# A change to a kernel

A Trainium2 kernel in raw Bass. Each change is traced through the code before it is run; then its result is given, and at the end why.

## The inputs

The reference program's inputs, by name, type and shape:

~~~text
x: float32 [6250, 256]
src: int32 [200000]
dst: int32 [200000]
edge_type_8: int32 [200000]
edge_weight1: float32 [200000, 1]
L0_gnn_weight: float32 [8, 256, 256]
L0_gnn_bias: float32 [256]
L1_gnn_Wq: float32 [256, 256]
L1_gnn_Wk: float32 [256, 256]
L1_gnn_Wv: float32 [256, 256]
L1_gnn_Wp: float32 [256, 256]
L1_gnn_bp: float32 [256]
L1_gnn_ln1_g: float32 [256]
L1_gnn_ln1_b: float32 [256]
L1_gnn_ln2_g: float32 [256]
L1_gnn_ln2_b: float32 [256]
L1_gnn_W1: float32 [256, 1024]
L1_gnn_b1: float32 [1024]
L1_gnn_W2: float32 [1024, 256]
L1_gnn_b2: float32 [256]
~~~

## The kernel

This version passes the check below. Parts that the changes do not touch are left out, as marked.

~~~python
from contextlib import ExitStack
import numpy as np
import concourse.bass as bass
from concourse import mybir
F32 = mybir.dt.float32
BF16 = mybir.dt.bfloat16
I32 = mybir.dt.int32
I16 = mybir.dt.int16
ALU = mybir.AluOpType
ACT = mybir.ActivationFunctionType
AX = mybir.AxisListType
P = 128
N, D, E = 6250, 256, 200000
REL, HEADS = 8, 8
HD = D // HEADS
FFN = 4 * D
FC = FFN // P
KC = D // P
LOG_P = 7
W = -(-N // P)
NP_ = W * P
JUNK = NP_ - 1
BLOCKS = 4
T = -(-E // (P * 16)) * 16
# ... lines 25 to 27 left out
RAW_G = -(-T // P)
WALK = T + W - 1
# ... lines 30 to 33 left out
AW = D + HEADS
CH = P // HEADS
# ... lines 36 to 38 left out
DST, SRC, WGT, REC = 0, 1, 2, 4
LOW = -1e30
EPS = 1e-5
SCALE = 1.0 / float(np.sqrt(HD))
class Count:
    def __init__(self, sem):
        self.sem = sem
    def done(self, e, i):
        e.wait_ge(self.sem, i + 1)
    def free(self, e, i, ring):
        if i >= ring:
            e.wait_ge(self.sem, i - ring + 1)
class Chain:
    def __init__(self, e, sem):
        self.e, self.sem, self.n = e, sem, 0
    def __call__(self, ins):
        self.upto(self.add(ins))
    def add(self, ins):
        ins.then_inc(self.sem, 1)
        self.n += 1
        return self.n
# ... lines 60 to 65 stand in the diff
        def sb(name, cols, dt=F32, rows=P):
            return ctx.enter_context(nc.sbuf_tensor(name, [rows, cols], dt))
        def sem(name):
            return ctx.enter_context(nc.semaphore(name))
# ... lines 70 to 74 left out
        x1_store = dram("x1_store", (NP_, D))
        edge_table = dram("edge_table", (T, P * REC))
        half_sorted = dram("half_sorted", (T, P * REC))
# ... lines 78 to 93 stand in the diff
        class Cut:
            def __init__(self, region):
                self.region, self.at = region, 0
            def __call__(self, cols, dt=F32):
                words = cols if dt in (F32, I32) else -(-cols // 2)
# ... lines 99 to 101 left out
                return piece if dt == F32 else piece.bitcast(dt)[:, 0:cols]
        cut = Cut(node_a)
        raw_i = {n: cut(RAW_G * P, I32) for n in ("src", "dst", "type")}
# ... lines 105 to 108 left out
        acc_w = node_a[:].rearrange("p (w d) -> p w d", w=W)
        cut = Cut(edge_s)
        win_c, loc_c, lo_c, hi_c, pos_c, q_c, c_c = (cut(T) for _ in range(7))
        int_c = cut(T, I32)
        cut = Cut(node_b)
        w0 = cut(KC * REL * D).rearrange("p (k r o) -> p k r o", k=KC, r=REL)
        xt_out = cut(2 * 4 * D).rearrange("p (s n) -> p s n", s=2)
        x_in = cut(3 * D).rearrange("p (s n) -> p s n", s=3)
# ... lines 117 to 125 left out
        cut = Cut(node_b)
# ... lines 127 to 137 left out
        cut = Cut(node_a)
# ... lines 139 to 141 left out
        cut = Cut(node_b)
# ... lines 143 to 146 left out
        cut = Cut(edge_s)
        wqkv = cut(KC * 3 * D).rearrange("p (k n) -> p k n", k=KC)
        bias0 = cut(D)
        x1t = cut(2 * D).rearrange("p (s k n) -> p s k n", s=2, k=KC)
        kv_out = cut(2 * 2 * D).rearrange("p (s n) -> p s n", s=2)
        cut = Cut(node_b)
        recs = cut(RAW_G * P * REC).rearrange("p (g e f) -> p g e f", g=RAW_G, e=P)
        u_row, w_row, wgt_i = cut(RAW_G * P), cut(RAW_G * P), cut(WALK)
        item_col, u_col, t_col = cut(RAW_G), cut(RAW_G), cut(RAW_G)
        u_int, t_int = cut(RAW_G, I32), cut(RAW_G, I32)
        item_row = edge_s[:, 0:WALK]
        cut = Cut(node_b)
# ... lines 159 to 161 left out
        parts = cut(2 * QUAD * HEADS).rearrange("p (s n) -> p s n", s=2)
        msgs = cut(2 * QUAD * AW).rearrange("p (s k n) -> p s k n", s=2, k=QUAD)
        cut = Cut(edge_s)
        wp = cut(KC * D).rearrange("p (k n) -> p k n", k=KC)
        w1 = cut(KC * FFN).rearrange("p (k n) -> p k n", k=KC)
# ... lines 167 to 177 stand in the diff
        same = node_b[:, CL // 2 + 300:CL // 2 + 556]
        row = [node_b[0:1, CL // 2 + 600 + 130 * i:CL // 2 + 600 + 130 * i + P] for i in range(12)]
        carry = node_b[:, CL // 2 + 2400:CL // 2 + 2402]
        score_v = edge_s[:].rearrange("p (j n) -> p j n", j=CJ)
        dst_x = node_b[:, CL // 2 + 2410:CL // 2 + 2410 + 512].rearrange("p (s n) -> p s n", s=2)
        class Windows:
            def __init__(self, e, name):
                self.e, self.regs = e, [e.alloc_register(f"{name}{k}") for k in range(2 * QUAD)]
            def load(self, q):
                r = self.regs[q % 2 * QUAD:(q % 2 + 1) * QUAD]
                self.e.reg_load(r, table[0:1, q * QUAD:(q + 1) * QUAD])
                return [self.e.snap(x, min_val=0, max_val=(W - 1) * AW) for x in r]
# ... lines 190 to 196 left out
        def phase(**parts):
            for n, todo in engines.items():
                todo.append(parts.get(n))
# ... lines 200 to 202 left out
        turned = [("src", raw_f["src"], c_c), ("row", raw_f["row"], pos_c)]
# ... lines 204 to 233 left out
        def make_consts(e):
# ... lines 235 to 247 left out
            e.sem_inc(s_consts, 1)
        def edges_float(e):
# ... lines 250 to 263 left out
            e.sem_inc(s_bad, 1)
# ... lines 265 to 288 left out
        def edges_cols(e):
            e.wait_ge(s_recz, 1)
            e.wait_ge(s_float, 3)
            for f, v in ((DST, raw_f["dst"]), (SRC, raw_f["src"]), (WGT, raw_w)):
                e.activation(rec[:, :, :, f], v.rearrange("p (g e) -> p g e", e=P), ACT.Copy).then_inc(s_rec, 1)
            for n, (v, g0) in enumerate(packs):
                e.wait_ge(s_turned, n + 1)
                cols = min(T - g0 * P, 512)
                to = turned[v][2]
                e.activation(to[:, g0 * P:g0 * P + cols], pb[:, n % 4, 0:cols], ACT.Copy).then_inc(s_cols, 1)
        phase(sync=load_edges, gpsimd=make_consts, vector=edges_float, tensor=edges_turn, scalar=edges_cols)
# ... lines 300 to 315 left out
        def order_rank(e):
            c = Chain(e, s_sv)
            for n, digits in enumerate(DIGITS):
# ... lines 319 to 328 left out
                e.sem_inc(s_digs, 1)
# ... lines 330 to 342 left out
                e.sem_inc(s_ranked, 1)
# ... lines 344 to 357 left out
        phase(sync=if_unsorted(order_io), vector=if_unsorted(order_rank), tensor=if_unsorted(order_count),
              gpsimd=if_unsorted(order_move))
        s_w0, s_x = sem("s_w0"), [sem("s_x0"), sem("s_x1")]
        s_xz, s_xtr, s_xtc, s_xm, s_xe = sem("s_xz"), sem("s_xtr"), sem("s_xtc"), sem("s_xm"), sem("s_xe")
# ... lines 362 to 367 left out
        def node_rows(w):
            return min(N - w * P, P)
        def x_slot(w):
            return 2 if w == W - 1 else w % 2
        def table_io(e):
            for k in range(KC):
                e.dma_start(w0[:, k, :, :], a["L0_gnn_weight"][:, k * P:(k + 1) * P, :].rearrange("r p o -> p r o"))\
                    .then_inc(s_w0, 16)
            def store(n):
                w, half = divmod(n, 2)
# ... lines 378 to 396 stand in the diff
                if w >= 1:
                    e.wait_ge(s_xtc, w)
                for k in range(KC):
                    ins = e.transpose(pb[:, 4, k * P:(k + 1) * P], x_in[:, x_slot(w), k * P:(k + 1) * P], ident[:])
                ins.then_inc(s_xtr, 1)
            turn(0)
            e.wait_ge(s_w0, 16 * KC)
            for w in range(W):
                if w + 1 < W:
                    turn(w + 1)
                e.wait_ge(s_xtc, w + 1)
                for half in range(2):
                    for q in range(2):
                        n = 4 * w + 2 * half + q
                        if n >= 4:
                            e.wait_ge(s_xe, n - 3)
                        for k in range(KC):
                            ins = e.matmul(pb[:, n % 4, :], x_t[:, w % 2, k, :],
# ... lines 415 to 424 stand in the diff
                if w >= 2:
                    e.wait_ge(s_xm, 4 * (w - 1))
                e.activation(x_t[:, w % 2, :, :], pb[:, 4, 0:D].rearrange("p (k n) -> p k n", k=KC), ACT.Copy)\
                    .then_inc(s_xtc, 1)
            turned_x(0)
            for w in range(W):
                if w + 1 < W:
                    turned_x(w + 1)
                for n in range(4 * w, 4 * w + 4):
# ... lines 434 to 437 left out
                    e.activation(xt_out[:, half % 2, (n % 2) * 512:(n % 2 + 1) * 512], pb[:, n % 4, :], ACT.Copy)\
# ... lines 439 to 444 left out
        def window_products(e):
            e.wait_ge(s_end, 1)
            for b in range(BLOCKS):
                ins = e.transpose(pb[:, 7, b * P:(b + 1) * P], end_t[:, b, :], ident[:])
            ins.then_inc(s_endt, 1)
            e.wait_ge(s_cmp, 1)
            for b in range(BLOCKS):
                if b >= 3:
                    e.wait_ge(s_win, b - 2)
                e.matmul(pb[0:1, 5 + b % 3, 0:BI], one_b, passed[:, b * BI:(b + 1) * BI], start=True, stop=True)\
                    .then_inc(s_endt, 1)
        def ranks(e):
            c = Chain(e, s_rank)
            e.memset(acc[:], 0.0).then_inc(s_accz, 1)
            e.memset(x_in[:, 2, :], 0.0).then_inc(s_xz, 1)
# ... lines 460 to 468 left out
            e.sem_inc(s_tot, 1)
# ... lines 470 to 481 left out
            e.sem_inc(s_end, 1)
            steps = [(b, w) for b in range(BLOCKS) for w in range(W)]
# ... lines 484 to 503 left out
            c.upto(taken[-1])
# ... lines 505 to 515 left out
            e.sem_inc(s_cmp, 1)
            for b in range(BLOCKS):
                e.wait_ge(s_endt, 2 + b)
# ... lines 519 to 525 stand in the diff
        hot, summed, added, opened, got = (Count(sem(n)) for n in (
            "s_hot", "s_summed", "s_added", "s_opened", "s_got"))
        ITEMS = BLOCKS * BI
# ... lines 529 to 532 left out
        def l0_gather(e):
            for i in range(ITEMS):
                b, u = divmod(i, BI)
                q, k = divmod(i, 4)
                if u == 0:
                    got.done(e, b)
                if k == 0 and q >= SUM_ROWS:
                    summed.done(e, (q - SUM_ROWS) * 4 + 3)
# ... lines 541 to 584 left out
        def l0_vector(e):
            win = Windows(e, "l0_win")
            at = {}
            def add(i):
                if i % QUAD == 0:
                    for k, w in enumerate(win.load(i // QUAD)):
                        at[i + k] = w
                summed.done(e, i)
                added.free(e, i, 1)
                to = acc[:, bass.ds(at[i], D)]
                e.tensor_tensor(to, to, pb[:, 3 + i % SUM_BANKS, 0:D], ALU.add).then_inc(added.sem, 1)
# ... lines 596 to 627 left out
        phase(scalar=l0_scalar, gpsimd=l0_gather, tensor=l0_tensor, vector=l0_vector)
        s_xall, s_wq, s_n1, s_stat, s_sq = sem("s_xall"), sem("s_wq"), sem("s_n1"), sem("s_stat"), sem("s_sq")
        s_norm, s_nt, s_ntc, s_qkv, s_qc, s_kvc = (sem(n) for n in (
# ... lines 631 to 633 left out
        x1 = node_b[:].rearrange("p (w d) -> p w d", w=W)
        def mid_io(e):
# ... lines 636 to 639 left out
            e.dma_start(x1[0:N - full_w * P, full_w, :], a["x"][full_w * P:N, :]).then_inc(s_xall, 16)
            e.dma_start(bias0, a["L0_gnn_bias"].rearrange("(a d) -> a d", a=1).to_broadcast([P, D]))\
                .then_inc(s_xall, 16)
            for n, name in enumerate(("L1_gnn_Wq", "L1_gnn_Wk", "L1_gnn_Wv")):
                e.dma_start(wqkv[:, :, n * D:(n + 1) * D], a[name].rearrange("(k p) n -> p k n", p=P))\
                    .then_inc(s_wq, 16)
            for w in range(W):
                e.wait_ge(s_norm, w + 1)
                e.dma_start(x1_store[w * P:(w + 1) * P, :], x1[:, w, :]).then_inc(s_x1st, 16)
# ... lines 649 to 652 left out
            e.wait_ge(s_kvst[0], 32 * (W - W // 2))
            e.wait_ge(s_kvst[1], 32 * (W // 2))
        def mid_vector(e):
# ... lines 656 to 710 stand in the diff
                e.activation(kv_out[:, w % 2, :], pb[:, 2 + w % 2, :], ACT.Copy).then_inc(s_kvc, 1)
        phase(sync=mid_io, vector=mid_vector, tensor=mid_tensor, scalar=mid_scalar)
        s_upad, s_uin, s_ucol, s_urow, s_tcol, s_trow = (sem(n) for n in (
# ... lines 714 to 716 left out
        def walk_io(e):
            e.wait_ge(s_upad, 1)
            last = edge_table[:, (P - 1) * REC + DST:(P - 1) * REC + DST + 1]
            g = T // P
            e.dma_start(u_col[:, 0:g].unsqueeze(2), last[0:g * P, :].rearrange("(g p) n -> p g n", p=P),
# ... lines 722 to 724 left out
        def walk_gather(e):
# ... lines 726 to 728 left out
            e.sem_inc(s_items, 1)
# ... lines 730 to 734 left out
        def walk_vector(e):
# ... lines 736 to 743 left out
            e.sem_inc(s_ucol, 1)
            e.wait_ge(s_urow, 1)
            for b in range(0, RAW_G, 4):
                n = min(RAW_G - b, 4) * P
                c(e.tensor_copy(u_row[:, b * P:b * P + n], pb[:, b // 4, 0:n]))
            for g in range(RAW_G):
                c(e.tensor_scalar(w_row, u_row, item_col[:, g:g + 1], None, ALU.is_lt, ALU.add,
                                  accum_out=t_col[:, g:g + 1]))
            c(e.tensor_scalar(t_col, t_col, float(T - 1), None, ALU.min))
            c(e.tensor_copy(t_int, t_col))
            e.sem_inc(s_tcol, 1)
            e.wait_ge(s_trow, 1)
            for b in range(0, WALK, 512):
                n = min(WALK - b, 512)
# ... lines 758 to 767 stand in the diff
            def spread(col):
                for g in range(RAW_G):
                    ins = e.matmul(pb[:, g // 4, (g % 4) * P:(g % 4 + 1) * P], col[:, g:g + 1].to_broadcast([P, P]),
                                   ident[:], start=True, stop=True)
# ... lines 772 to 777 left out
            for g in range(RAW_G):
                if g >= 4:
                    e.wait_ge(s_recc, 3 * (g - 3))
                for f in (DST, SRC, WGT):
                    ins = e.transpose(pb[:, 4 + g % 4, f * P:(f + 1) * P], recs[:, g, :, f], ident[:])
                ins.then_inc(s_rect, 1)
        def walk_scalar(e):
# ... lines 785 to 791 stand in the diff
            for ch in range(CH):
                e.activation(edge_s[:].rearrange("p (j c h) -> p c j h", c=CH, h=HEADS)[:, ch, :, :],
                             wgt_i[:, ch * CJ:(ch + 1) * CJ].unsqueeze(2).to_broadcast([P, CJ, HEADS]), ACT.Copy)\
                    .then_inc(s_pre1, 1)
        phase(sync=walk_io, gpsimd=walk_gather, vector=walk_vector, tensor=walk_tensor, scalar=walk_scalar)
        score_c = edge_s[:].rearrange("p (j c h) -> p c j h", c=CH, h=HEADS)
        def score_parts(q):
            got, i = [], q * QUAD
            while i < (q + 1) * QUAD:
                ch, j = divmod(i, CJ)
                n = min((q + 1) * QUAD - i, CJ - j)
                got.append((i - q * QUAD, n, score_c[:, ch, j:j + n, :]))
# ... lines 804 to 806 left out
        a_spread, a_hot, a_q, a_mul, a_red, a_add = (Count(sem(n)) for n in (
# ... lines 808 to 843 left out
        def a_vector(e):
# ... lines 845 to 849 left out
            def multiply(q):
# ... lines 851 to 853 left out
                e.tensor_tensor(prods[:, q % 2, :].rearrange("p (b n) -> p b n", b=2),
                                rows[:, q % ROW_RING, :, :].rearrange("p (b k) n -> p b (k n)", b=2),
                                pb[:, 2 + q % 2 * 2:4 + q % 2 * 2, :], ALU.mult).then_inc(a_mul.sem, 1)
# ... lines 857 to 861 left out
            def add(q):
                a_red.done(e, q)
                part = parts[:, q % 2, :].rearrange("p (k h) -> p k h", h=HEADS)
                for first, n, to in score_parts(q):
                    ins = e.scalar_tensor_tensor(to, part[:, first:first + n, :], SCALE, to, ALU.mult, ALU.add)
                ins.then_inc(a_add.sem, 1)
# ... lines 868 to 876 left out
        phase(gpsimd=a_gather, tensor=a_tensor, vector=a_vector)
# ... lines 878 to 883 left out
        def max_tensor(e):
            for n in range(PIECES):
# ... lines 886 to 889 left out
                j0, nj = pieces[n]
# ... lines 891 to 895 left out
            for r in range(3):
                e.wait_ge(s_ends, r + 1)
                e.transpose(pb[0:1, 4, r * P:(r + 1) * P], small[:, r:r + 1], ident[:]).then_inc(s_edge, 1)
# ... lines 899 to 901 left out
            e.transpose(pb[0:1, 6, 0:P], small[:, 3:4], ident[:]).then_inc(s_edge, 1)
# ... lines 903 to 905 left out
            for n in range(PIECES):
                if n >= 2:
                    e.wait_ge(s_sub, n - 1)
                j0, nj = pieces[n]
                for q in range(nj):
                    ins = e.transpose(pb[:, n % 2, q * P:(q + 1) * P], scan_s[:, (j0 + q) * P:(j0 + q + 1) * P],
                                      ident[:])
                ins.then_inc(s_mb, 1)
        def max_scalar(e):
            def expand(n):
                if n >= 2:
                    e.wait_ge(s_mt, n - 1)
# ... lines 918 to 924 stand in the diff
            for n, (j0, nj) in enumerate(pieces):
                if n + 1 < PIECES:
                    expand(n + 1)
                e.wait_ge(s_mt, n + 1)
                e.activation(scan_s[:, j0 * P:(j0 + nj) * P], pb[:, n % 2, 0:nj * P], ACT.Copy).then_inc(s_mc, 1)
            for c in range(CH):
                e.wait_ge(s_sub, PIECES)
                part_ = edge_s[:, c * CJ * HEADS:(c + 1) * CJ * HEADS]
                e.activation(part_, part_, ACT.Exp).then_inc(s_exp, 1)
        def max_vector(e):
            c = Chain(e, s_ms)
            PL = PJ * P
            for n, (j0, nj) in enumerate(pieces):
# ... lines 938 to 943 left out
                if n == 0:
                    c(e.tensor_copy(dst_t[:, 0:1], dst_t[:, 1:2]))
                    c(e.tensor_copy(small[:, 0:1], dst_t[:, 1:2]))
                    e.sem_inc(s_ends, 1)
# ... lines 948 to 951 left out
            e.sem_inc(s_ends, 1)
# ... lines 953 to 955 left out
            e.sem_inc(s_ends, 1)
            e.wait_ge(s_edge, 3)
            first, last, value, cont, whole, step, base, t0 = row[0:8]
# ... lines 959 to 968 left out
            def carry_in(shift):
# ... lines 970 to 985 left out
                e.sem_inc(s_ends, 1)
# ... lines 987 to 993 left out
            e.sem_inc(s_ends, 1)
# ... lines 995 to 1000 left out
            e.sem_inc(s_car, 1)
            for n, (j0, nj) in enumerate(pieces):
                e.wait_ge(s_mb, n + 1)
                to = edge_s[:, j0 * P:(j0 + nj) * P]
                e.tensor_tensor(to, to, pb[:, n % 2, 0:nj * P], ALU.subtract).then_inc(s_sub, 1)
        phase(scalar=max_scalar, tensor=max_tensor, vector=max_vector)
        s_vg = [sem(f"s_vg{k}") for k in range(ROW_RING)]
        b_exp, b_hot, b_msg, b_sum, b_add = (Count(sem(n)) for n in (
# ... lines 1009 to 1027 left out
        def b_vector(e):
# ... lines 1029 to 1035 left out
            def add(q, k, at):
                i = q * QUAD + k
                b_sum.done(e, i)
                b_add.free(e, i, 1)
                to = acc[:, bass.ds(at[k], AW)]
                e.tensor_tensor(to, to, pb[:, i % 8, 0:AW], ALU.add).then_inc(b_add.sem, 1)
            for q in range(QUADS + 1):
                if q:
                    at = win.load(q - 1)
                if q < QUADS:
                    b_sum.free(e, (q + 1) * QUAD - 1, 2 * QUAD)
                for k in range(QUAD):
                    if q < QUADS:
                        ins = hot_of(q, k)
                    if q < QUADS and k == QUAD - 1:
                        ins.then_inc(b_hot.sem, 1)
                        rows_in(e, q, s_vg)
                        b_exp.done(e, q)
                        e.tensor_tensor(msgs[:, q % 2, :, 0:D].rearrange("p k (h d) -> p k h d", h=HEADS),
                                        rows[:, q % ROW_RING, :, :].rearrange("p k (h d) -> p k h d", h=HEADS),
                                        msgs[:, q % 2, :, D:AW].unsqueeze(3).to_broadcast([P, QUAD, HEADS, HD]),
                                        ALU.mult).then_inc(b_msg.sem, 1)
                    if q:
# ... lines 1059 to 1070 stand in the diff
            e.dma_start(w1, a["L1_gnn_W1"].rearrange("(k p) n -> p k n", p=P)).then_inc(s_fw, 16)
            e.dma_start(w2, a["L1_gnn_W2"].rearrange("(k p) n -> p k n", p=P)).then_inc(s_fw, 16)
            e.dma_start(b1c, a["L1_gnn_b1"].rearrange("(k p) -> p k", p=P), allow_slow_non_contiguous=True)\
                .then_inc(s_fw, 16)
            for n in vec:
# ... lines 1076 to 1224 stand in the diff
            for todo in engines[name]:
                if todo is not None:
                    todo(e)
                meet(e)
        @block.sync
        def _(e):
            run(e, "sync")
        @block.gpsimd
        def _(e):
            run(e, "gpsimd")
        @block.scalar
        def _(e):
            run(e, "scalar")
        @block.tensor
        def _(e):
            run(e, "tensor")
        @block.vector
        def _(e):
# ... lines 1243 to 1260 left out
~~~

## The check

Each version is built for the chip and then run in the instruction-level simulator with its race detector on. The run must end, and the outputs must be finite and agree with the reference within bounds. A version can fail by a data race, a semaphore race, a deadlock, NaN or inf, wrong values, a read of memory that it has not written, or a refusal by the build. The simulator fills memory that was never written with NaN and refuses most reads of bytes that still belong to an earlier tile. The race detector takes semaphore waits and drains, with what follows from them, as order. Queue order serves between TensorE's matmuls and transposes, except in the row-tile case below; on another engine it does not order a compute instruction's write after an earlier compute instruction's read, whatever the distance. It also counts as data races, when nothing orders them, two engines on one PSUM bank and 32-partition quadrant, reads included; two matmuls from different row tiles of one tiling mode into one bank and quadrant; and two Pool instructions in which different Q7 cores both read or both write the same 16 partitions, the cores being counted from each operand's start partition. A wait on an engine's compute instruction covers its earlier compute instructions. Most reads of SBUF or PSUM bytes last written under another tensor's name are refused, padding included.

## Change 1, to the kernel above

~~~diff
--- before.py
+++ after.py
@@ -60,6 +60,17 @@
     def upto(self, n):
         if n > 0:
             self.e.wait_ge(self.sem, n)
+def staggered(chain, items, *steps):
+    items = list(items)
+    done = [[] for _ in steps]
+    for n in range(len(items) + len(steps) - 1):
+        for k, step in enumerate(steps):
+            if 0 <= n - k < len(items):
+                if k:
+                    chain.upto(done[k - 1][n - k])
+                ins = step(items[n - k])
+                done[k].append(chain.add(ins) if ins is not None else 0)
+    chain.upto(chain.n)
 def build(nc, a, out):
     ctx = ExitStack()
     with ctx:
@@ -78,16 +89,20 @@
         node_a = sb("node_a", W * AW)
         node_b = sb("node_b", W * D)
         edge_s = sb("edge_s", WALK * HEADS)
-        src_i, dst_i = sb("src_i", WALK, I32), sb("dst_i", WALK)
-        dl_i, dl_b = sb("dl_i", WALK), sb("dl_b", WALK, BF16)
+        walk_s = sb("walk_s", 3 * WALK + WALK // 2)
+        src_i, dst_i, dl_i = (walk_s[:, k * WALK:(k + 1) * WALK] for k in range(3))
+        src_i = src_i.bitcast(I32)
+        dl_b = walk_s[:, 3 * WALK:].bitcast(BF16)
         table = sb("table", max(BLOCKS * BI, WALK), I32)
         iota_q = sb("iota_q", 512)
         iota_s = sb("iota_s", 512, I16)
         iota_p = sb("iota_p", 1)
         ident, tri, ones = sb("ident", P), sb("tri", P), sb("ones", 512)
         ident_b = sb("ident_b", P, BF16)
-        stats = sb("stats", 2 * 6)
+        STATS = 3
+        stats = sb("stats", STATS * 6)
         mv = sb("mv", W * 2)
+        mv2 = sb("mv2", 2 * W * 2)
         rstd, nmr = sb("rstd", W), sb("nmr", W)
         small = sb("small", 64)
         pb = ctx.enter_context(nc.psum_tensor("pb", [P, 8, 512], F32))
@@ -167,11 +182,12 @@
         w2 = cut(FC * D).rearrange("p (k n) -> p k n", k=FC)
         vec = {n: cut(D) for n in ("bp", "ln1_g", "ln1_b", "ln2_g", "ln2_b", "b2")}
         b1c = cut(FC)
-        att = cut(2 * D).rearrange("p (s n) -> p s n", s=2)
         att_t = cut(2 * D).rearrange("p (s k n) -> p s k n", s=2, k=KC)
-        h1_t = cut(KC * 512).rearrange("p (k n) -> p k n", k=KC)
-        hid = cut(FC * 512).rearrange("p (k n) -> p k n", k=FC)
-        recip = cut(HEADS * 2).rearrange("p (s n) -> p s n", s=2)
+        h1_t = cut(2 * KC * 512).rearrange("p (s k n) -> p s k n", s=2, k=KC)
+        hid = [r.rearrange("p (k n) -> p k n", k=FC) for r in (cut(FC * 512), walk_s[:, 0:FC * 512])]
+        CHUNK = 8
+        recip = sb("recip", CHUNK * HEADS)
+        roots_s = sb("roots_s", 2 * 3 * CHUNK)
         scan_s = node_a[:, 0:CL]
         pen = node_b[:, 0:CL // 2 + 1].bitcast(BF16)[:, 0:CL + 1]
         dst_t = node_b[:, CL // 2 + 1:CL // 2 + 1 + 257]
@@ -378,19 +394,18 @@
                 e.wait_ge(s_xe, 2 * (n + 1))
                 e.dma_start(xt_v[w * P:(w + 1) * P, half * 4:half * 4 + 4, :],
                             xt_out[:, n % 2, :].rearrange("p (r o) -> p r o", r=4)).then_inc(s_xst[n % 2], 16)
-            for w in range(W + 1):
-                if w < W:
-                    if w == W - 1:
-                        e.wait_ge(s_xz, 1)
-                    elif w >= 2:
-                        e.wait_ge(s_xtr, w - 1)
-                    e.dma_start(x_in[0:node_rows(w), x_slot(w), :], a["x"][w * P:w * P + node_rows(w), :])\
-                        .then_inc(s_x[w % 2], 16)
-                if w >= 1:
-                    store(2 * w - 2)
-                    store(2 * w - 1)
+            for n in range(2 * W):
+                store(n)
             e.wait_ge(s_xst[0], 16 * W)
             e.wait_ge(s_xst[1], 16 * W)
+        def table_x(e):
+            for w in range(W):
+                if w == W - 1:
+                    e.wait_ge(s_xz, 1)
+                elif w >= 2:
+                    e.wait_ge(s_xtr, w - 1)
+                e.dma_start(x_in[0:node_rows(w), x_slot(w), :], a["x"][w * P:w * P + node_rows(w), :])\
+                    .then_inc(s_x[w % 2], 16)
         def table_products(e):
             def turn(w):
                 e.wait_ge(s_x[w % 2], 16 * (w // 2 + 1))
@@ -415,10 +430,9 @@
                                            w0[:, k, half * 4 + q * 2:half * 4 + q * 2 + 2, :],
                                            start=(k == 0), stop=(k == KC - 1))
                         ins.then_inc(s_xm, 1)
-                if w == W // 3:
+                if w == W // 4:
                     count_products(e)
-                if w == W // 2:
-                    window_products(e)
+            window_products(e)
         def table_copies(e):
             def turned_x(w):
                 e.wait_ge(s_xtr, w + 1)
@@ -519,7 +533,7 @@
                 c(e.tensor_scalar(table[0:1, b * BI:(b + 1) * BI], pb[0:1, 5 + b % 3, 0:BI], float(W - 1), float(AW),
                                   ALU.min, ALU.mult))
                 e.sem_inc(s_win, 1)
-        phase(sync=table_io, tensor=table_products, scalar=table_copies, vector=ranks)
+        phase(sync=table_io, gpsimd=table_x, tensor=table_products, scalar=table_copies, vector=ranks)
         s_rows = [sem(f"s_rows{k}") for k in range(SUM_ROWS)]
         built, weighed, moved, sort_done, s_extract = (Count(sem(n)) for n in (
             "s_built", "s_weighed", "s_moved", "s_sort_done", "s_extract"))
@@ -656,55 +670,65 @@
             c = Chain(e, s_n1)
             e.memset(x1[:, W - 1, :], 0.0).then_inc(s_xpad, 1)
             e.wait_ge(s_xall, 48)
-            for w in range(W):
-                z = acc_w[:, w, 0:D]
-                c(e.tensor_tensor(z, z, bias0, ALU.add))
-                c(e.scalar_tensor_tensor(x1[:, w, :], z, 0.0, x1[:, w, :], ALU.max, ALU.add))
-                c(e.bn_stats(stats[:, 0:6], x1[:, w, :]))
-                c(e.bn_aggr(mv[:, 2 * w:2 * w + 2], stats[:, 0:6]))
+            staggered(
+                c, range(W),
+                lambda w: e.tensor_tensor(acc_w[:, w, 0:D], acc_w[:, w, 0:D], bias0, ALU.add),
+                lambda w: e.scalar_tensor_tensor(x1[:, w, :], acc_w[:, w, 0:D], 0.0, x1[:, w, :], ALU.max, ALU.add),
+                lambda w: e.bn_stats(stats[:, w % STATS * 6:(w % STATS + 1) * 6], x1[:, w, :]),
+                lambda w: e.bn_aggr(mv[:, 2 * w:2 * w + 2], stats[:, w % STATS * 6:(w % STATS + 1) * 6]))
             c(e.tensor_scalar(rstd[:], mv[:].rearrange("p (w t) -> p t w", t=2)[:, 1, :], EPS, None, ALU.add))
             e.sem_inc(s_stat, 1)
             e.wait_ge(s_sq, 1)
             c(e.reciprocal(rstd[:], rstd[:]))
             c(e.scalar_tensor_tensor(nmr[:], mv[:].rearrange("p (w t) -> p t w", t=2)[:, 0, :], -1.0, rstd[:],
                                      ALU.mult, ALU.mult))
-            for w in range(W + 1):
+            for w in range(W + 2):
                 if w < W:
                     e.tensor_scalar(x1[:, w, :], x1[:, w, :], rstd[:, w:w + 1], nmr[:, w:w + 1], ALU.mult, ALU.add)\
                         .then_inc(s_norm, 1)
-                if w >= 1:
-                    e.wait_ge(s_qkv, 2 * w)
-                    e.tensor_copy(acc_w[:, w - 1, 0:D], pb[:, 4 + (w - 1) % 2, 0:D]).then_inc(s_qc, 1)
+                if w >= 2:
+                    v = w - 2
+                    e.wait_ge(s_qkv, 2 * v + 2)
+                    e.tensor_copy(acc_w[:, v, 0:D], pb[:, 4 + v % 4, 0:D]).then_inc(s_qc, 1)
         def mid_tensor(e):
+            def turn(w):
+                e.wait_ge(s_norm, w + 1)
+                if w >= 2:
+                    e.wait_ge(s_ntc, w - 1)
+                for k in range(KC):
+                    ins = e.transpose(pb[:, w % 2, k * P:(k + 1) * P], x1[:, w, k * P:(k + 1) * P], ident[:])
+                ins.then_inc(s_nt, 1)
             e.wait_ge(s_wq, 48)
+            turn(0)
             for w in range(W):
-                e.wait_ge(s_norm, w + 1)
-                if w >= 1:
-                    e.wait_ge(s_ntc, w)
-                for k in range(KC):
-                    ins = e.transpose(pb[:, 0, k * P:(k + 1) * P], x1[:, w, k * P:(k + 1) * P], ident[:])
-                ins.then_inc(s_nt, 1)
+                if w + 1 < W:
+                    turn(w + 1)
                 e.wait_ge(s_ntc, w + 1)
                 if w >= 2:
                     e.wait_ge(s_kvc, w - 1)
-                    e.wait_ge(s_qc, w - 1)
                 for k in range(KC):
                     ins = e.matmul(pb[:, 2 + w % 2, :], x1t[:, w % 2, k, :], wqkv[:, k, D:3 * D],
                                    start=(k == 0), stop=(k == KC - 1))
                 ins.then_inc(s_qkv, 1)
+                if w >= 4:
+                    e.wait_ge(s_qc, w - 3)
                 for k in range(KC):
-                    ins = e.matmul(pb[:, 4 + w % 2, 0:D], x1t[:, w % 2, k, :], wqkv[:, k, 0:D],
+                    ins = e.matmul(pb[:, 4 + w % 4, 0:D], x1t[:, w % 2, k, :], wqkv[:, k, 0:D],
                                    start=(k == 0), stop=(k == KC - 1))
                 ins.then_inc(s_qkv, 1)
         def mid_scalar(e):
             e.wait_ge(s_stat, 1)
             e.activation(rstd[:], rstd[:], ACT.Sqrt).then_inc(s_sq, 1)
-            for w in range(W):
+            def turned(w):
                 e.wait_ge(s_nt, w + 1)
                 if w >= 2:
                     e.wait_ge(s_qkv, 2 * (w - 1))
-                e.activation(x1t[:, w % 2, :, :], pb[:, 0, 0:D].rearrange("p (k n) -> p k n", k=KC), ACT.Copy)\
+                e.activation(x1t[:, w % 2, :, :], pb[:, w % 2, 0:D].rearrange("p (k n) -> p k n", k=KC), ACT.Copy)\
                     .then_inc(s_ntc, 1)
+            turned(0)
+            for w in range(W):
+                if w + 1 < W:
+                    turned(w + 1)
                 e.wait_ge(s_qkv, 2 * w + 1)
                 if w >= 2:
                     e.wait_ge(s_kvst[w % 2], 32 * (w // 2))
@@ -758,10 +782,10 @@
                 c(e.tensor_tensor(w_row[:, b:b + n], item_row[:, b:b + n], pb[:, b // 512, 0:n], ALU.subtract))
             c(e.tensor_scalar(table[0:1, 0:WALK], w_row[0:1, 0:WALK], float(AW), None, ALU.mult))
             e.wait_ge(s_recc, 3 * RAW_G)
-            c(e.scalar_tensor_tensor(dl_i[:], w_row[:, 0:WALK], -float(P), dst_i[:], ALU.mult, ALU.add))
-            c(e.tensor_copy(dl_b[:], dl_i[:]))
+            c(e.scalar_tensor_tensor(dl_i, w_row[:, 0:WALK], -float(P), dst_i, ALU.mult, ALU.add))
+            c(e.tensor_copy(dl_b, dl_i))
             for bound, op in ((0.0, ALU.is_lt), (float(P), ALU.is_ge)):
-                c(e.tensor_scalar(u_row[:, 0:WALK], dl_i[:], bound, LOW, op, ALU.mult))
+                c(e.tensor_scalar(u_row[:, 0:WALK], dl_i, bound, LOW, op, ALU.mult))
                 c(e.tensor_tensor(wgt_i, wgt_i, u_row[:, 0:WALK], ALU.add))
             e.sem_inc(s_wgt, 1)
         def walk_tensor(e):
@@ -785,7 +809,7 @@
             for g in range(RAW_G):
                 e.wait_ge(s_rect, g + 1)
                 n = min(WALK - g * P, P)
-                for f, to in ((DST, dst_i[:]), (SRC, src_i[:]), (WGT, wgt_i)):
+                for f, to in ((DST, dst_i), (SRC, src_i), (WGT, wgt_i)):
                     e.activation(to[:, g * P:g * P + n], pb[:, 4 + g % 4, f * P:f * P + n], ACT.Copy)\
                         .then_inc(s_recc, 1)
             e.wait_ge(s_wgt, 1)
@@ -918,7 +942,7 @@
                 j0, nj = pieces[n]
                 for q in range(nj):
                     ins = e.activation(dst_x[:, n % 2, q * P:(q + 1) * P].rearrange("p (c h) -> p c h", h=HEADS),
-                                       dst_i[:].rearrange("p (c j) -> p j c", c=CH)[:, j0 + q, :]
+                                       dst_i.rearrange("p (c j) -> p j c", c=CH)[:, j0 + q, :]
                                        .unsqueeze(2).to_broadcast([P, CH, HEADS]), ACT.Copy)
                 ins.then_inc(s_dx, 1)
             expand(0)
@@ -1059,12 +1083,18 @@
                         add(q - 1, k, at)
         phase(scalar=b_scalar, gpsimd=b_gather, tensor=b_tensor, vector=b_vector)
         s_fw, s_x1l = sem("s_fw"), sem("s_x1l")
-        s_fc, s_att, s_ft, s_ftc, s_fp, s_fz = (sem(n) for n in ("s_fc", "s_att", "s_ft", "s_ftc", "s_fp", "s_fz"))
-        s_fsq, s_fst = sem("s_fsq"), sem("s_fst")
-        s_h1, s_h1t, s_h1c, s_hm, s_hg, s_ym, s_yz = (sem(n) for n in (
-            "s_h1", "s_h1t", "s_h1c", "s_hm", "s_hg", "s_ym", "s_yz"))
-        s_res, s_store = sem("s_res"), sem("s_store")
-        groups = [list(range(g, min(g + 4, W))) for g in range(0, W, 4)]
+        s_fc, s_rooted, s_vars = sem("s_fc"), sem("s_rooted"), sem("s_vars")
+        f_att, f_turn, f_turned, f_proj, f_z, f_h1, f_h1turn, f_h1t, f_w1, f_gelu, f_w2, f_y, f_out = (
+            Count(sem("s_f_" + n)) for n in ("att", "turn", "turned", "proj", "z", "h1", "h1turn", "h1t", "w1", "gelu",
+                                             "w2", "y", "out"))
+        s_store = sem("s_store")
+        chunks = [list(range(w, min(w + CHUNK, W))) for w in range(0, W, CHUNK)]
+        groups = [list(range(w, min(w + 4, W))) for w in range(0, W, 4)]
+        STEPS = len(chunks) + 4
+        def chunk(n):
+            return chunks[n] if 0 <= n < len(chunks) else []
+        def groups_of(n):
+            return [g for g, ws in enumerate(groups) if ws[0] in chunk(n)]
         def f_io(e):
             e.dma_start(x1, x1_store.rearrange("(w p) d -> p w d", p=P)).then_inc(s_x1l, 16)
             e.dma_start(wp, a["L1_gnn_Wp"].rearrange("(k p) n -> p k n", p=P)).then_inc(s_fw, 16)
@@ -1076,149 +1106,174 @@
                 e.dma_start(vec[n], a["L1_gnn_" + n].rearrange("(a d) -> a d", a=1).to_broadcast([P, D]))\
                     .then_inc(s_fw, 16)
             for w in range(W):
-                e.wait_ge(s_res, w + 1)
+                f_out.done(e, w)
                 e.dma_start(out[w * P:w * P + node_rows(w), :], x1[0:node_rows(w), w, :]).then_inc(s_store, 16)
             e.wait_ge(s_store, 16 * W)
         def f_vector(e):
             c = Chain(e, s_fc)
             e.wait_ge(s_fw, 16 * (4 + len(vec)))
             e.wait_ge(s_x1l, 16)
-            def stat(w, z):
-                c(e.bn_stats(stats[:, 0:6], z))
-                c(e.bn_aggr(mv[:, 2 * w:2 * w + 2], stats[:, 0:6]))
+            moments = [m.rearrange("p (w t) -> p w t", t=2) for m in
+                       (mv[:], mv2[:, 0:2 * W], mv2[:, 2 * W:4 * W])]
+            rs = roots_s[:].rearrange("p (v k i) -> p v k i", v=2, k=3)
+            c(e.memset(roots_s[:], 1.0))
+            def z(w):
+                return acc_w[:, w, 0:D]
+            def stat(k, data=z):
+                def slot(w):
+                    return stats[:, w % STATS * 6:(w % STATS + 1) * 6]
+                return (lambda w: e.bn_stats(slot(w), data(w)),
+                        lambda w: e.bn_aggr(moments[k][:, w, :], slot(w)))
+            def scale_of(k, w):
+                return rs[:, 0, k, w % CHUNK:w % CHUNK + 1], rs[:, 1, k, w % CHUNK:w % CHUNK + 1]
+            def norm(k, g, b):
+                return (lambda w: e.tensor_scalar(z(w), z(w), *scale_of(k, w), ALU.mult, ALU.add),
+                        lambda w: e.tensor_tensor(z(w), z(w), vec[g], ALU.mult),
+                        lambda w: e.tensor_tensor(z(w), z(w), vec[b], ALU.add))
             def roots(n):
-                c(e.tensor_scalar(rstd[:], mv[:].rearrange("p (w t) -> p t w", t=2)[:, 1, :], EPS, None, ALU.add))
-                e.sem_inc(s_fst, 1)
-                e.wait_ge(s_fsq, n)
-                c(e.reciprocal(rstd[:], rstd[:]))
-                c(e.scalar_tensor_tensor(nmr[:], mv[:].rearrange("p (w t) -> p t w", t=2)[:, 0, :], -1.0, rstd[:],
-                                         ALU.mult, ALU.mult))
-            def norm(z, w, g, b):
-                c(e.tensor_scalar(z, z, rstd[:, w:w + 1], nmr[:, w:w + 1], ALU.mult, ALU.add))
-                c(e.tensor_tensor(z, z, vec[g], ALU.mult))
-                c(e.tensor_tensor(z, z, vec[b], ALU.add))
-            for w in range(W + 1):
-                if w < W:
-                    if w >= 2:
-                        e.wait_ge(s_ft, w - 1)
-                    c(e.tensor_scalar(recip[:, w % 2, :], acc_w[:, w, D:AW], 1e-30, None, ALU.max))
-                    c(e.reciprocal(recip[:, w % 2, :], recip[:, w % 2, :]))
-                    e.tensor_tensor(att[:, w % 2, :].rearrange("p (h d) -> p h d", h=HEADS),
-                                    acc_w[:, w, 0:D].rearrange("p (h d) -> p h d", h=HEADS),
-                                    recip[:, w % 2, :].unsqueeze(2).to_broadcast([P, HEADS, HD]), ALU.mult)\
-                        .then_inc(s_att, 1)
-                if w >= 1:
-                    v = w - 1
-                    z = acc_w[:, v, 0:D]
-                    e.wait_ge(s_fp, v + 1)
-                    e.wait_ge(s_att, v + 1)
-                    e.tensor_tensor(z, pb[:, 2 + v % 2, 0:D], x1[:, v, :], ALU.add).then_inc(s_fz, 1)
-                    e.wait_ge(s_fz, v + 1)
-                    c(e.tensor_tensor(z, z, vec["bp"], ALU.add))
-                    stat(v, z)
-            roots(1)
-            n = 0
-            for g, ws in enumerate(groups + [None]):
-                if ws:
-                    for w in ws:
-                        norm(acc_w[:, w, 0:D], w, "ln1_g", "ln1_b")
-                    e.sem_inc(s_h1, 1)
-                if g:
-                    for v in groups[g - 1]:
-                        z = acc_w[:, v, 0:D]
-                        e.wait_ge(s_ym, n + 1)
-                        e.tensor_tensor(z, z, pb[:, 6 + n % 2, 0:D], ALU.add).then_inc(s_yz, 1)
-                        n += 1
-                        e.wait_ge(s_yz, n)
-                        c(e.tensor_tensor(z, z, vec["b2"], ALU.add))
-            for w in range(W):
-                stat(w, acc_w[:, w, 0:D])
-            roots(2)
-            for w in range(W):
-                z = acc_w[:, w, 0:D]
-                norm(z, w, "ln2_g", "ln2_b")
-                c(e.tensor_tensor(z, z, x1[:, w, :], ALU.add))
-                stat(w, z)
-            roots(3)
-            for w in range(W):
-                e.tensor_scalar(x1[:, w, :], acc_w[:, w, 0:D], rstd[:, w:w + 1], nmr[:, w:w + 1], ALU.mult, ALU.add)\
-                    .then_inc(s_res, 1)
+                now = [(k, ws) for k, ws in enumerate((chunk(n), chunk(n - 2), chunk(n - 3))) if ws]
+                if not now:
+                    return
+                for k, ws in now:
+                    c(e.tensor_scalar(rs[:, 0, k, 0:len(ws)], moments[k][:, ws[0]:ws[-1] + 1, 1], EPS, None, ALU.add))
+                e.sem_inc(s_vars, 1)
+                e.wait_ge(s_rooted, n + 1)
+                c(e.reciprocal(roots_s[:, 0:3 * CHUNK], roots_s[:, 0:3 * CHUNK]))
+                for k, ws in now:
+                    c(e.scalar_tensor_tensor(rs[:, 1, k, 0:len(ws)], moments[k][:, ws[0]:ws[-1] + 1, 0], -1.0,
+                                             rs[:, 0, k, 0:len(ws)], ALU.mult, ALU.mult))
+            def first_done(w):
+                e.sem_inc(f_h1.sem, 1)
+            def read_y(ws):
+                def add_y(w):
+                    f_w2.done(e, w)
+                    return e.tensor_tensor(z(w), z(w), pb[:, 6 + w % 2, 0:D], ALU.add)
+                def y_read(w):
+                    e.sem_inc(f_y.sem, 1)
+                    return e.tensor_tensor(z(w), z(w), vec["b2"], ALU.add)
+                staggered(c, ws, add_y, y_read, *stat(1))
+            def attention(ws):
+                n = len(ws)
+                den = recip[:, 0:n * HEADS]
+                c(e.tensor_scalar(den.rearrange("p (w h) -> p w h", h=HEADS), acc_w[:, ws[0]:ws[-1] + 1, D:AW],
+                                  1e-30, None, ALU.max))
+                c(e.reciprocal(den, den))
+                for i, w in enumerate(ws):
+                    v = z(w).rearrange("p (h d) -> p h d", h=HEADS)
+                    e.tensor_tensor(v, v, den[:, i * HEADS:(i + 1) * HEADS].unsqueeze(2)
+                                    .to_broadcast([P, HEADS, HD]), ALU.mult).then_inc(f_att.sem, 1)
+            def project(ws):
+                def add_x(w):
+                    f_proj.done(e, w)
+                    f_att.done(e, w)
+                    return e.tensor_tensor(z(w), pb[:, 2 + w % 2, 0:D], x1[:, w, :], ALU.add)
+                def z_read(w):
+                    e.sem_inc(f_z.sem, 1)
+                    return e.tensor_tensor(z(w), z(w), vec["bp"], ALU.add)
+                staggered(c, ws, add_x, z_read, *stat(0))
+            for n in range(STEPS):
+                if chunk(n - 1):
+                    staggered(c, chunk(n - 1), *norm(0, "ln1_g", "ln1_b"), first_done)
+                if chunk(n - 3):
+                    staggered(c, chunk(n - 3), *norm(1, "ln2_g", "ln2_b"),
+                              lambda w: e.tensor_tensor(z(w), z(w), x1[:, w, :], ALU.add), *stat(2))
+                for w in chunk(n - 4):
+                    e.tensor_scalar(x1[:, w, :], z(w), *scale_of(2, w), ALU.mult, ALU.add).then_inc(f_out.sem, 1)
+                if chunk(n):
+                    attention(chunk(n))
+                net = groups_of(n - 2)
+                if net:
+                    read_y(groups[net[0]])
+                if chunk(n):
+                    project(chunk(n))
+                for g in net[1:]:
+                    read_y(groups[g])
+                roots(n)
         def f_tensor(e):
             e.wait_ge(s_fw, 16 * (4 + len(vec)))
-            for w in range(W):
-                e.wait_ge(s_att, w + 1)
-                if w >= 1:
-                    e.wait_ge(s_ftc, w)
+            def net_in(g):
+                ws = groups[g]
+                cols = len(ws) * P
+                for w in ws:
+                    f_h1.done(e, w)
+                    f_h1t.free(e, w, 2)
+                    for k in range(KC):
+                        ins = e.transpose(pb[:, 1, w % 2 * D + k * P:w % 2 * D + (k + 1) * P],
+                                          acc_w[:, w, k * P:(k + 1) * P], ident[:])
+                    ins.then_inc(f_h1turn.sem, 1)
+                f_h1t.done(e, ws[-1])
+                for f in range(FC):
+                    m = g * FC + f
+                    f_gelu.free(e, m, 2)
+                    for k in range(KC):
+                        ins = e.matmul(pb[:, 4 + m % 2, 0:cols], w1[:, k, f * P:(f + 1) * P],
+                                       h1_t[:, g % 2, k, 0:cols], start=(k == 0), stop=(k == KC - 1))
+                    ins.then_inc(f_w1.sem, 1)
+            def net_out(g):
+                f_gelu.done(e, g * FC + FC - 1)
+                for i, w in enumerate(groups[g]):
+                    f_y.free(e, w, 2)
+                    for f in range(FC):
+                        ins = e.matmul(pb[:, 6 + w % 2, 0:D], hid[g % 2][:, f, i * P:(i + 1) * P], w2[:, f, :],
+                                       start=(f == 0), stop=(f == FC - 1))
+                    ins.then_inc(f_w2.sem, 1)
+            def turn(w):
+                f_att.done(e, w)
+                f_turned.free(e, w, 2)
                 for k in range(KC):
-                    ins = e.transpose(pb[:, 0, k * P:(k + 1) * P], att[:, w % 2, k * P:(k + 1) * P], ident[:])
-                ins.then_inc(s_ft, 1)
-                e.wait_ge(s_ftc, w + 1)
-                if w >= 2:
-                    e.wait_ge(s_fz, w - 1)
-                for k in range(KC):
-                    ins = e.matmul(pb[:, 2 + w % 2, 0:D], att_t[:, w % 2, k, :], wp[:, k, :],
-                                   start=(k == 0), stop=(k == KC - 1))
-                ins.then_inc(s_fp, 1)
-            n = m = t = 0
-            for g, ws in enumerate(groups):
-                cols = len(ws) * P
-                e.wait_ge(s_h1, g + 1)
+                    ins = e.transpose(pb[:, 0, w % 2 * D + k * P:w % 2 * D + (k + 1) * P],
+                                      acc_w[:, w, k * P:(k + 1) * P], ident[:])
+                ins.then_inc(f_turn.sem, 1)
+            def project(ws):
                 for i, w in enumerate(ws):
-                    if t >= 2:
-                        e.wait_ge(s_h1c, t - 1)
+                    if i == 0:
+                        turn(w)
+                    if i + 1 < len(ws):
+                        turn(w + 1)
+                    f_turned.done(e, w)
+                    f_z.free(e, w, 2)
                     for k in range(KC):
-                        ins = e.transpose(pb[:, t % 2, k * P:(k + 1) * P], acc_w[:, w, k * P:(k + 1) * P], ident[:])
-                    ins.then_inc(s_h1t, 1)
-                    t += 1
-                e.wait_ge(s_h1c, t)
-                for f in range(FC):
-                    if m >= 2:
-                        e.wait_ge(s_hg, m - 1)
-                    for k in range(KC):
-                        ins = e.matmul(pb[:, 4 + m % 2, 0:cols], w1[:, k, f * P:(f + 1) * P], h1_t[:, k, 0:cols],
+                        ins = e.matmul(pb[:, 2 + w % 2, 0:D], att_t[:, w % 2, k, :], wp[:, k, :],
                                        start=(k == 0), stop=(k == KC - 1))
-                    ins.then_inc(s_hm, 1)
-                    m += 1
-                e.wait_ge(s_hg, m)
-                for i, w in enumerate(ws):
-                    if n >= 2:
-                        e.wait_ge(s_yz, n - 1)
-                    for f in range(FC):
-                        ins = e.matmul(pb[:, 6 + n % 2, 0:D], hid[:, f, i * P:(i + 1) * P], w2[:, f, :],
-                                       start=(f == 0), stop=(f == FC - 1))
-                    ins.then_inc(s_ym, 1)
-                    n += 1
+                    ins.then_inc(f_proj.sem, 1)
+            for n in range(STEPS):
+                net = groups_of(n - 2)
+                for g in net:
+                    net_in(g)
+                if net:
+                    net_out(net[0])
+                project(chunk(n))
+                for g in net[1:]:
+                    net_out(g)
         def f_scalar(e):
             e.wait_ge(s_fw, 16 * (4 + len(vec)))
-            for w in range(W):
-                e.wait_ge(s_ft, w + 1)
-                if w >= 2:
-                    e.wait_ge(s_fp, w - 1)
-                e.activation(att_t[:, w % 2, :, :], pb[:, 0, 0:D].rearrange("p (k n) -> p k n", k=KC), ACT.Copy)\
-                    .then_inc(s_ftc, 1)
-            e.wait_ge(s_fst, 1)
-            e.activation(rstd[:], rstd[:], ACT.Sqrt).then_inc(s_fsq, 1)
-            m = t = n = 0
-            for g, ws in enumerate(groups):
+            def net(g):
+                ws = groups[g]
                 cols = len(ws) * P
                 for i, w in enumerate(ws):
-                    e.wait_ge(s_h1t, t + 1)
-                    e.wait_ge(s_hm, g * FC) if g else None
-                    e.activation(h1_t[:, :, i * P:(i + 1) * P],
-                                 pb[:, t % 2, 0:D].rearrange("p (k n) -> p k n", k=KC), ACT.Copy).then_inc(s_h1c, 1)
-                    t += 1
+                    f_h1turn.done(e, w)
+                    f_w1.free(e, g * FC + FC - 1, 2 * FC)
+                    e.activation(h1_t[:, g % 2, :, i * P:(i + 1) * P],
+                                 pb[:, 1, w % 2 * D:(w % 2 + 1) * D].rearrange("p (k n) -> p k n", k=KC), ACT.Copy)\
+                        .then_inc(f_h1t.sem, 1)
                 for f in range(FC):
-                    e.wait_ge(s_hm, m + 1)
-                    if g:
-                        e.wait_ge(s_ym, n)
-                    e.activation(hid[:, f, 0:cols], pb[:, 4 + m % 2, 0:cols], ACT.Gelu, bias=b1c[:, f:f + 1])\
-                        .then_inc(s_hg, 1)
-                    m += 1
-                n += len(ws)
-            e.wait_ge(s_fst, 2)
-            e.activation(rstd[:], rstd[:], ACT.Sqrt).then_inc(s_fsq, 1)
-            e.wait_ge(s_fst, 3)
-            e.activation(rstd[:], rstd[:], ACT.Sqrt).then_inc(s_fsq, 1)
+                    f_w1.done(e, g * FC + f)
+                    if g >= 2:
+                        f_w2.done(e, groups[g - 2][-1])
+                    e.activation(hid[g % 2][:, f, 0:cols], pb[:, 4 + (g * FC + f) % 2, 0:cols], ACT.Gelu,
+                                 bias=b1c[:, f:f + 1]).then_inc(f_gelu.sem, 1)
+            for n in range(STEPS):
+                for g in groups_of(n - 2):
+                    net(g)
+                for w in chunk(n):
+                    f_turn.done(e, w)
+                    f_proj.free(e, w, 2)
+                    e.activation(att_t[:, w % 2, :, :],
+                                 pb[:, 0, w % 2 * D:(w % 2 + 1) * D].rearrange("p (k n) -> p k n", k=KC), ACT.Copy)\
+                        .then_inc(f_turned.sem, 1)
+                if chunk(n) or chunk(n - 2) or chunk(n - 3):
+                    e.wait_ge(s_vars, n + 1)
+                    e.activation(roots_s[:, 0:3 * CHUNK], roots_s[:, 0:3 * CHUNK], ACT.Sqrt).then_inc(s_rooted, 1)
         phase(sync=f_io, vector=f_vector, tensor=f_tensor, scalar=f_scalar)
         block = ctx.enter_context(nc.Block())
         def run(e, name):
~~~

### Trace

1. The hunks, in order.
 - `staggered` is a new helper on `Chain`.
 - `walk_s` replaces `src_i`, `dst_i`, `dl_i`, `dl_b`. `stats` gets three slots, and `mv2` is new.
 - The last-phase cuts of `edge_s` change: `h1_t` doubles, the second `hid` lies in `walk_s`, and `recip` and `roots_s` are new tensors.
 - The `x_in` loads move from `table_io` to `table_x` on gpsimd, using `s_x`, `s_xz`, `s_xtr`.
 - `window_products` moves to the end of `table_products`, and `count_products` to `W // 4`.
 - The mid phase uses transpose banks 0 and 1, kv banks 2 and 3, and q banks 4 to 7.
 - The walk phase only changes names.
 - The last phase is rewritten with chunks of 8 windows. It uses bank 0 for attention transposes, 1 for net transposes, 2 and 3 for projection, 4 and 5 for w1, and 6 and 7 for w2.

2. Sizes. W = 49 and T = 98 * 16 = 1568, so WALK = 1616. `walk_s` has 4848 + 808 = 5656 words, and the bf16 view of the last 808 words has 1616 elements, as before. The second `hid` needs 8 * 512 = 4096 words, which fits. The cuts of `edge_s` are 512 + 2048 + 2048 + 1536 + 8 + 512 + 2048 + 4096 = 12808 of 12928 words. New tensors add about 1.3 KB in total. The last phase drops 17 semaphores and creates 17. Space closes.

3. `staggered` in the mid phase. Is a stats slot reused too early? `bn_aggr(w)` is added at n = w + 3, and `bn_stats(w + 3)` is issued at n = w + 5. Just before the latter comes `chain.upto(done[1][w+3])`, an instruction added at n = w + 4. That count is above the count of `bn_aggr(w)`, so the wait covers it. Each step also waits for its predecessor's result. Closed by `chain.upto(done[k - 1][n - k])`.

4. Mid phase banks. `turn(w+1)` writes bank (w+1) % 2 after `s_ntc >= w`, so the copy of window w-1 from that bank has ended while the copy of w reads the other bank. The q product of w writes bank 4 + w % 4 after `s_qc >= w - 3`, which covers window w-4. For `x1t`, `turned(w)` waits for `s_qkv >= 2*(w-1)`, both products of w-2. Vector runs norm(w) before the q copy of w-2, and tensor is at most one turn ahead, so no cycle forms.

5. Table loads, first and middle trips. `table_x` issues w = 0 and 1 at once on `s_x[0]` and `s_x[1]`. Load w = 2 waits for `s_xtr >= 1`, the transpose of window 0, which itself waited for `s_x[0] >= 16`. So for w = 2 to 47 each load follows full completion of the previous load on its semaphore. At w = 20, `s_xtr >= 19` covers turn(18).

6. Table loads, last trip. w = W - 1 = 48 takes the branch `e.wait_ge(s_xz, 1)` and skips the `elif`. `s_xz` comes from the zeroing of slot 2 at the start of `ranks`. The load goes to slot 2 but increments `s_x[48 % 2] = s_x[0]`. The previous user of `s_x[0]` is load 46. What orders load 46 before load 48? Load 47 waited for `s_xtr >= 46`, meaning turn(0) to turn(45). turn(45) waited on `s_x[1]`, and the latest wait on `s_x[0]` before it is turn(44), for 368. Nothing on gpsimd waits for turn(46).

7. The consequence for the waits. turn(46) waits for `s_x[0] >= 16 * 24 = 384`. Loads 0, 2, ..., 44 give 368. Load 46 brings 384 and load 48 brings 400, and both may be in flight. Part of 48's increments and part of 46's can meet 384. The Trainium skill's DMA page says exactly this of two DMAs in flight that share one semaphore, and that completion is not FIFO per issuing engine, so being on one queue does not help.

8. Did the old loop close this? At trip 47, after load 47, it ran `store(92)` and `store(93)`, and these wait for `s_xe` counts of window 46's products. That needs turn(46), and so load 46. Only then did trip 48 issue its load. The removed stores carried the missing order, and the new `table_x` has no replacement. This is a finding: a semaphore race in the table phase.

9. `window_products` after all windows. Vector in `ranks` blocks on `s_endt`, but the table copies are on scalar and depend only on tensor and the stores. Its banks 5 to 7 are distinct from 0 to 4. No cycle appears in the printed lines.

10. Last phase, attention transposes. `turn(w)` writes `pb[:, 0, w % 2 * D + ...]`. Both halves are columns of bank 0, since 2 * 256 = 512 fp32 is one bank. For `project(chunk(0))`: turn(0), then turn(1) issued before `f_turned.done(e, 0)`. `f_turned.free(e, 1, 2)` does nothing for 1 < 2. Scalar, after `f_turn.done(e, 0)`, reads bank 0 columns 0 to 255 while tensor may write columns 256 to 511. For w = 3, `free` waits only for count 2, so the read of window 2 is open. The PSUM page makes disjoint columns of one bank and quadrant collide. Second finding: a bank conflict.

11. Net transposes do the same in bank 1: w waits `f_h1t.free(e, w, 2)`, and the scalar read of w-1 is unordered with the write of w. It repeats the second finding.

12. Other last-phase rings. `h1_t[:, g % 2]` is rewritten after `f_w1.free(e, g*8+7, 16)`, count g*8-8, which covers group g-2. `hid[g % 2]` waits for `f_w2.done` of the last window of g-2. `roots_s` is set to 1.0 in all 48 columns before the first square root, so no unwritten bytes are read. In `read_y`, the bank is released by `e.sem_inc(f_y.sem, 1)` after the chain wait. For order, tensor runs net_in, net_out(first), project, net_out(rest), and vector consumes in the same sequence, so no cycle was found.

13. Weighing. Both faults hold by missing order. The `s_x[0]` one lies in the table phase, long before the last phase, so it is met first if the detector treats two outstanding DMAs on one semaphore as ambiguous. The kernel's own pairs `s_x0`, `s_x1` exist to avoid just that. If that wait were accepted, the bank 0 conflict would follow as a data race. The forecast is a semaphore race, with a data race second.

Verdict before the run: it fails with a semaphore race (chance of passing: 3 in 100).

### Result

The version failed with a semaphore race.

~~~text
SemaphoreRace: Pool (I-10224) increments semaphore 123:s_x0 from 384 to 400 and is not ordered after PE (I-37527)'s wait for it >= 384, which can be met by Pool (I-10220) (incremented it to 384) and also by this update: on hardware the wait may pass after either.
~~~

## Trying a fix

Steps 6 to 8: Pool's I-10220 is load 46, I-10224 load 48, and PE's I-37527 is turn(46), waiting for 384 on s_x0. The final load must also wait for s_xtr >= 47. The patch also mends steps 10 and 11, and one unordered overwrite of roots_s.

~~~diff
--- before.py
+++ after.py
@@ -403,5 +403,5 @@
                 if w == W - 1:
                     e.wait_ge(s_xz, 1)
-                elif w >= 2:
+                if w >= 2:
                     e.wait_ge(s_xtr, w - 1)
                 e.dma_start(x_in[0:node_rows(w), x_slot(w), :], a["x"][w * P:w * P + node_rows(w), :])\
@@ -1180,4 +1180,6 @@
                 for w in chunk(n - 4):
                     e.tensor_scalar(x1[:, w, :], z(w), *scale_of(2, w), ALU.mult, ALU.add).then_inc(f_out.sem, 1)
+                if chunk(n - 4):
+                    f_out.done(e, chunk(n - 4)[-1])
                 if chunk(n):
                     attention(chunk(n))
@@ -1197,5 +1199,5 @@
                 for w in ws:
                     f_h1.done(e, w)
-                    f_h1t.free(e, w, 2)
+                    f_h1t.free(e, w, 1)
                     for k in range(KC):
                         ins = e.transpose(pb[:, 1, w % 2 * D + k * P:w % 2 * D + (k + 1) * P],
@@ -1220,5 +1222,5 @@
             def turn(w):
                 f_att.done(e, w)
-                f_turned.free(e, w, 2)
+                f_turned.free(e, w, 1)
                 for k in range(KC):
                     ins = e.transpose(pb[:, 0, w % 2 * D + k * P:w % 2 * D + (k + 1) * P],
~~~

Load 48 now follows turn(46), so it cannot meet that wait. Ring 1 orders each transpose after the previous copy of its bank; the copies need only products already issued, so no cycle forms. At n = 9 no chain wait stood between the reads of roots_s by chunk 5's outputs and the write in roots(9); f_out.done supplies it. No space is added. Left-out lines remain the risk. Chance of passing: 80 in 100.

The patched version passed the check.

The pass confirms the four hunks together; no run tested one alone, so the bank and `roots_s` faults rest on the code, and the patched version was not run on a chip. It cures the race: load 48 waits for the one turn it lacked. Ring 1 is needed while both column halves share a bank; it gives up the overlap of a transpose with the copy of the window before. The printed lines show no other place to mend.

## Why change 1 failed

The message names an increment to 400 that is not ordered after a wait for 384. The rule is that an increment that a wait did not count must be ordered after that wait, or after the increments that it counted. The load for w = 48 was ordered after neither.

In the earlier kernel `store(93)` protected these lines: it waits for `s_xe` >= 188, all products of window 46, before the sync loop issues the last load.

The Trainium skill's DMA page supports the rule: with two DMAs in flight on one semaphore, the later one's early increments can fill the count before the earlier data has landed. A chip could therefore transpose stale rows of window 46 (not run).

The trace in hindsight. The forecast of a semaphore race was right. Steps 6 to 8 decided it and hold. Step 9 leans on left-out lines of `ranks`. The result settles the doubt in step 13 about two outstanding DMAs on one semaphore. The bank conflict of steps 10 and 11 was never reported by a run; the patched version removes it with ring 1. Step 12 did not look at the rewriting of `rs[:, 0, 2, 0:1]` at n = 9, right after the `f_out` instructions that read it, with no wait between; the patched version adds that wait, and no run showed this race either.

To carry over. When DMA loads move from a loop that also waited for stores to another engine, check for each load, the special last one included, that it is ordered after its semaphore's previous wait, or after the completion of the loads that this wait counts.
